# Edge-sum stage on bf16 matmuls: each fp32 edge piece split into three bf16 parts by the Vector and Scalar engines, with new hand-off semaphores and reused SBUF

A Trainium2 kernel in raw Bass, reviewed for correctness before it was run.

## The reference

~~~python
import numpy as np
import jax
import jax.numpy as jnp
def _softmax(x, axis=-1):
    return jax.nn.softmax(x, axis=axis)
def _gelu(x):
    return jax.nn.gelu(x, approximate=True)
def _silu(x):
    return jax.nn.silu(x)
def _sigmoid(x):
    return jax.nn.sigmoid(x)
def _layernorm(x, axis=-1, eps=1e-05):
    m = jnp.mean(x, axis=axis, keepdims=True)
    v = jnp.var(x, axis=axis, keepdims=True)
    return (x - m) / jnp.sqrt(v + eps)
def _scatter_add(tgt, idx, src, axis=0):
    return tgt.at[idx].add(src)
def _segment_sum(src, seg, n):
    return jax.ops.segment_sum(src, seg, n)
kernel_name = 'mk_gnn_ffn_d1_gnn_r32_bfd571'
def setup_inputs(seed: int=0):
    np.random.seed(seed)
    _w = jnp.asarray
    def _rec_inputs():
        import jax
        import jax.numpy as jnp
        _gk = jax.random.key(seed)
        x = -0.0003713 + 1 * jax.random.normal(jax.random.fold_in(_gk, 1), (3125, 256), jnp.float32)
        src = jax.random.randint(jax.random.fold_in(_gk, 2), (50000,), 0, 3125, jnp.int32)
        dst = jnp.minimum((3125 * jax.random.uniform(jax.random.fold_in(_gk, 3), (50000,)) ** 2.0).astype(jnp.int32), 99999)
        _o = jnp.argsort(dst, stable=True)
        src = src[_o]
        dst = dst[_o]
        edge_attr_32 = 0.000189758 + 1.00013 * jax.random.normal(jax.random.fold_in(_gk, 11), (50000, 32), jnp.float32)
        return (x, src, dst, edge_attr_32)
    x, src, dst, edge_attr_32 = _rec_inputs()
    def _L0_gnn_setup():
        import jax, jax.numpy as jnp
        import numpy as np
        N_NODES = 50000
        N_EDGES = 50000
        IN_CH = 256
        ADAPTER = 64
        EDGE_DIM = 32
        key = jax.random.key(seed)
        ks = jax.random.split(key, 12)
        s = lambda k, shape: jax.random.normal(k, shape, dtype=jnp.float32) * 0.05
        x = jax.random.normal(ks[0], (N_NODES, IN_CH), dtype=jnp.float32)
        edge_index = jax.random.randint(ks[1], (2, N_EDGES), 0, N_NODES, dtype=jnp.int64)
        edge_attr = jax.random.normal(ks[2], (N_EDGES, EDGE_DIM), dtype=jnp.float32)
        return {'x': x, 'edge_index': edge_index, 'edge_attr': edge_attr, 'W_down': s(ks[3], (ADAPTER, IN_CH)), 'b_down': jnp.zeros((ADAPTER,), jnp.float32), 'W_time': s(ks[4], (ADAPTER, EDGE_DIM)), 'b_time': jnp.zeros((ADAPTER,), jnp.float32), 'W_fusion': s(ks[5], (ADAPTER, 2 * ADAPTER)), 'b_fusion': jnp.zeros((ADAPTER,), jnp.float32), 'W_up': s(ks[6], (IN_CH, ADAPTER)), 'b_up': jnp.zeros((IN_CH,), jnp.float32)}
    _L0_gnn_all = _L0_gnn_setup()
    _L0_gnn_in = {k: v for k, v in _L0_gnn_all.items() if k in ('W_down', 'b_down', 'W_time', 'b_time', 'W_fusion', 'b_fusion', 'W_up', 'b_up')}
    del _L0_gnn_all
    def _L0_ffn_setup():
        import jax, jax.numpy as jnp
        import numpy as np
        B, K, D = (512, 16, 256)
        E = 32
        H = int(D * 0.25)
        key = jax.random.key(seed)
        ks = jax.random.split(key, 7)
        d_rs = D ** (-0.5)
        h_rs = H ** (-0.5)
        x = jax.random.normal(ks[0], (B, K, D), dtype=jnp.float32)
        router_w = jax.random.uniform(ks[1], (E, D), jnp.float32, -d_rs, d_rs)
        router_b = jax.random.uniform(ks[2], (E,), jnp.float32, -d_rs, d_rs)
        W1 = jax.random.uniform(ks[3], (E, D, H), jnp.float32, -h_rs, h_rs)
        b1 = jax.random.uniform(ks[4], (E, H), jnp.float32, -h_rs, h_rs)
        W2 = jax.random.uniform(ks[5], (E, H, D), jnp.float32, -d_rs, d_rs)
        b2 = jax.random.uniform(ks[6], (E, D), jnp.float32, -d_rs, d_rs)
        return {'x': x, 'router_w': router_w, 'router_b': router_b, 'W1': W1, 'b1': b1, 'W2': W2, 'b2': b2}
    _L0_ffn_all = _L0_ffn_setup()
    _L0_ffn_in = {k: v for k, v in _L0_ffn_all.items() if k in ('router_w', 'router_b', 'W1', 'b1', 'W2', 'b2')}
    del _L0_ffn_all
    return {'x': x, 'src': src, 'dst': dst, 'edge_attr_32': edge_attr_32, 'L0_gnn_W_down': _L0_gnn_in['W_down'], 'L0_gnn_b_down': _L0_gnn_in['b_down'], 'L0_gnn_W_time': _L0_gnn_in['W_time'], 'L0_gnn_b_time': _L0_gnn_in['b_time'], 'L0_gnn_W_fusion': _L0_gnn_in['W_fusion'], 'L0_gnn_b_fusion': _L0_gnn_in['b_fusion'], 'L0_gnn_W_up': _L0_gnn_in['W_up'], 'L0_gnn_b_up': _L0_gnn_in['b_up'], 'L0_ffn_router_w': _L0_ffn_in['router_w'], 'L0_ffn_router_b': _L0_ffn_in['router_b'], 'L0_ffn_W1': _L0_ffn_in['W1'], 'L0_ffn_b1': _L0_ffn_in['b1'], 'L0_ffn_W2': _L0_ffn_in['W2'], 'L0_ffn_b2': _L0_ffn_in['b2']}
def reference(x, src, dst, edge_attr_32, L0_gnn_W_down, L0_gnn_b_down, L0_gnn_W_time, L0_gnn_b_time, L0_gnn_W_fusion, L0_gnn_b_fusion, L0_gnn_W_up, L0_gnn_b_up, L0_ffn_router_w, L0_ffn_router_b, L0_ffn_W1, L0_ffn_b1, L0_ffn_W2, L0_ffn_b2):
    import jax
    import jax.numpy as jnp
    def _L0_gnn_ref(x, edge_index, edge_attr, W_down, b_down, W_time, b_time, W_fusion, b_fusion, W_up, b_up):
        import jax, jax.numpy as jnp
        import numpy as np
        N_NODES = 50000
        N_EDGES = 50000
        IN_CH = 256
        ADAPTER = 64
        EDGE_DIM = 32
        n = x.shape[0]
        node_feat = jax.nn.relu(x @ W_down.T + b_down)
        time_feat = jax.nn.relu(edge_attr @ W_time.T + b_time)
        src = edge_index[0]
        sums = jax.ops.segment_sum(time_feat, src, num_segments=n)
        counts = jax.ops.segment_sum(jnp.ones((time_feat.shape[0],), jnp.float32), src, num_segments=n)
        node_time_feat = sums / jnp.maximum(counts, 1.0)[:, None]
        combined = jnp.concatenate([node_feat, node_time_feat], axis=-1)
        fused = jax.nn.relu(combined @ W_fusion.T + b_fusion)
        out = fused @ W_up.T + b_up
        return x + out
    def _L0_ffn_ref(x, router_w, router_b, W1, b1, W2, b2):
        import jax, jax.numpy as jnp
        import numpy as np
        B, K, D = (512, 16, 256)
        E = 32
        H = int(D * 0.25)
        xf = x.reshape(-1, D)
        logits = xf @ router_w.T + router_b
        idx = jnp.argmax(logits, axis=-1)
        w1t = jnp.take(W1, idx, axis=0)
        h = jnp.einsum('nd,ndh->nh', xf, w1t) + jnp.take(b1, idx, axis=0)
        h = jax.nn.relu(h)
        w2t = jnp.take(W2, idx, axis=0)
        out = jnp.einsum('nh,nhd->nd', h, w2t) + jnp.take(b2, idx, axis=0)
        out = jax.nn.relu(out)
        return out.reshape(x.shape)
    edge_index = jnp.stack([src, dst])
    x = x + _L0_gnn_ref(_layernorm(x, axis=-1), edge_index, edge_attr_32, L0_gnn_W_down, L0_gnn_b_down, L0_gnn_W_time, L0_gnn_b_time, L0_gnn_W_fusion, L0_gnn_b_fusion, L0_gnn_W_up, L0_gnn_b_up)
    x = x + _L0_ffn_ref(_layernorm(x, axis=-1)[None], L0_ffn_router_w, L0_ffn_router_b, L0_ffn_W1, L0_ffn_b1, L0_ffn_W2, L0_ffn_b2)[0]
    return x
_drawn_inputs = setup_inputs
def setup_inputs(seed=0):
    import zlib
    import numpy as np
    out = dict(_drawn_inputs(seed))
    spreads = {'L0_gnn_b_down': (0.0, 0.8),
     'L0_gnn_b_time': (0.0, 2.0),
     'L0_gnn_b_fusion': (0.0, 0.395),
     'L0_gnn_b_up': (0.0, 0.1)}
    factors = {'edge_attr_32': 8.0, 'L0_gnn_W_time': 8.0, 'L0_ffn_b1': 8.0, 'L0_ffn_b2': 4.568}
    for name, (base, spread) in spreads.items():
        noise = np.random.default_rng([zlib.crc32(name.encode()), seed]).standard_normal(out[name].shape)
        drawn = base * np.exp(spread * noise) if base else spread * noise
        out[name] = jnp.asarray(drawn.astype(out[name].dtype))
    for name, factor in factors.items():
        out[name] = (out[name] * factor).astype(out[name].dtype)
    return out
~~~

## The kernel before

This version passed the check below.

Parts that the change does not touch are left out, as marked.

~~~python
from contextlib import ExitStack
import numpy as np
import concourse.bass as bass
from concourse import mybir
P = 128
NODES, CH, EDGES, ED = 3125, 256, 50000, 32
AD = 64
EXPERTS = 32
NB = -(-NODES // P)
CHUNKS, PAIRS, BATCH = 7, 4, 7
CT = PAIRS * 2 * BATCH
ET = CHUNKS * CT
GRP, GRPS = 4, 5
PIECE = GRPS * GRP
ST = PAIRS * PIECE
assert ET * P >= EDGES and ST >= CT + NB - 1 and ST <= P
ROW = AD + 2
PER_BANK, SLOT = 7, 72
BANK = 512
XT = NB + EXPERTS - 1
PRE = 5
NG = NB // PRE
PRE_HALVES = range(0, 2), range(2, PRE)
assert NB % PRE == 0
UP = AD + EXPERTS + 1
RING = 8
TROW = CH + 2
NO_NODE = NB * P - 1
assert NO_NODE >= NODES
EPS = 1e-5
f32, bf16, i32, u32 = mybir.dt.float32, mybir.dt.bfloat16, mybir.dt.int32, mybir.dt.uint32
ALU, ACT = mybir.AluOpType, mybir.ActivationFunctionType
AXX = mybir.AxisListType.X
ds = bass.ds
class Count:
    def __init__(self, eng, sem):
        self.eng, self.sem, self.n = eng, sem, 0
    def after(self, ins):
        ins.then_inc(self.sem, 1)
        self.n = self.n + 1
        self.eng.wait_ge(self.sem, self.n)
    def loop(self, i, start, stop, steps, body):
        n0 = self.n
# ... lines 44 to 47 left out
def program(nc, x, src, attr_3, attr_1, wd_t, bd, wt_t, bt, wf_t, bf, wu_t, bu, wu_b, rw_t, rb, w1, b1, w2, b2, out):
    ctx = ExitStack()
    with ctx:
        def sb(name, shape, dt=f32):
            return ctx.enter_context(nc.sbuf_tensor(name, shape, dt))
        def sem(name):
            return ctx.enter_context(nc.semaphore(name))
        edges_sorted = nc.dram_tensor("edges_sorted", (CHUNKS * P * ST, ROW), f32, kind="Internal").ap()
        tokens = nc.dram_tensor("tokens", (NB * P, TROW), f32, kind="Internal").ap()
# ... lines 57 to 62 left out
        part_i = sb("part_i", [P, 1], i32)
        part = sb("part", [P, 1])
        slot_w = sb("slot_w", [P, NB])
        empty_row = sb("empty_row", [P, PIECE * ROW])
        zrow = sb("zrow", [1, BANK], bf16)
        blocks_left = sb("blocks_left", [P, NB])
# ... lines 69 to 79 left out
        pos_i = sb("pos_i", [P, CT], i32)
        pos_h = sb("pos_h", [P, CT], i32)
        pos_l = sb("pos_l", [P, CT], i32)
        cend = sb("cend", [P, EXPERTS + 1])
        cnt = sb("cnt", [P, EXPERTS])
        nt_i = sb("nt_i", [P, EXPERTS], i32)
        nt = sb("nt", [P, EXPERTS])
        tend = sb("tend", [P, EXPERTS])
        base = sb("base", [P, EXPERTS])
        le = sb("le", [P, EXPERTS])
        off = sb("off", [P, 1])
        attr_sb = sb("attr_sb", [3 * ED + 1, 2, 3 * P])
        ring = sb("ring", [P, 2, BATCH * ROW])
        idx_ring = sb("idx_ring", [P, 2, BATCH], u32)
        edges_sb = sb("edges_sb", [P, 2, PIECE * ROW])
        node_oh = sb("node_oh", [P, GRPS, GRP * P])
        wd_sb = sb("wd_sb", [P, 2, AD + EXPERTS])
        bd_sb = sb("bd_sb", [AD, 1])
        wt_sb = sb("wt_sb", [3 * ED + 1, 3 * AD])
        wt1_sb = sb("wt1_sb", [ED + 1, AD])
        wf_sb = sb("wf_sb", [P, AD])
        bf_sb = sb("bf_sb", [AD, 1])
        wu_sb = sb("wu_sb", [UP, CH + 2 * EXPERTS])
        wub_sb = sb("wub_sb", [P, 2, UP])
        rw_sb = sb("rw_sb", [P, 2, EXPERTS])
        rwc = wd_sb[:, :, AD:AD + EXPERTS]
        rb_sb = sb("rb_sb", [P, EXPERTS])
        b1_sb = sb("b1_sb", [P, EXPERTS * AD])
        w1_sb = sb("w1_sb", [P, EXPERTS * 2 * AD])
        w2_sb = sb("w2_sb", [AD + 1, EXPERTS * CH])
        token = sb("token", [P, NB, TROW])
        xs = token[:, :, 0:CH]
        nrm = sb("nrm", [P, PRE, CH])
        tmean = sb("tmean", [P, NB * AD])
        combT = sb("combT", [P, NB * P])
        stats = sb("stats", [P, PRE, 6])
        mv5 = sb("mv5", [P, PRE, 2])
        mv = sb("mv", [P, NB, 2])
        rstd = sb("rstd", [P, NB])
        gain = sb("gain", [P, NB])
        rcount = sb("rcount", [P, NB])
        xT = sb("xT", [P, 3, 2 * P])
        lgT_all = sb("lgT_all", [P, NB * P])
        lgT = lgT_all[0:AD + EXPERTS, :]
        fT = sb("fT", [UP, PRE * P])
        hT = sb("hT", [AD + 1, 2 * P])
        parts = sb("parts", [P, NB, 2 * EXPERTS])
        logits_sb = parts[:, :, EXPERTS:2 * EXPERTS]
        top = sb("top", [P, NB])
# ... lines 129 to 136 left out
        sums = ctx.enter_context(nc.psum_tensor("sums", [P, 4 * BANK], f32))
        tfp = ctx.enter_context(nc.psum_tensor("tfp", [P, 2 * BANK], f32))
        trp = ctx.enter_context(nc.psum_tensor("trp", [P, BANK], f32))
        mmp = ctx.enter_context(nc.psum_tensor("mmp", [P, BANK], f32))
        banks = [sums[:, k * BANK:(k + 1) * BANK] for k in range(4)]
        tf_p = [tfp[:, h * BANK:(h + 1) * BANK] for h in range(2)]
        HALF = PRE * P // 2
# ... lines 144 to 151 left out
        res_p = [b[:, 0:CH] for b in banks[0:2]]
        slots = sums[:, :].rearrange("p (k c) -> p k c", k=4)
        before_p, total_p, table_p = mmp[:, 0:EXPERTS], mmp[:, 64:64 + EXPERTS], mmp[0:1, 128:256]
        consts = sem("consts")
        ones_set = sem("ones_set")
        src_in, x_in, gw_in, mw_in, late_in = sem("src_in"), sem("x_in"), sem("gw_in"), sem("mw_in"), sem("late_in")
        cleared = sem("cleared")
        wt_zero, wu_zero = sem("wt_zero"), sem("wu_zero")
        attr_in = [sem(f"attr_in{h}") for h in range(2)]
        tf_done = [sem(f"tf_done{h}") for h in range(2)]
        ring_ready = [sem(f"ring_ready{h}") for h in range(2)]
        scattered = [sem(f"scattered{h}") for h in range(2)]
        edges_in = [sem(f"edges_in{h}") for h in range(2)]
        oh_ready = [sem(f"oh_ready{r}") for r in range(GRPS)]
        oh_used = [sem(f"oh_used{r}") for r in range(GRPS)]
        dve_step, act_step, pe_step, pool_step = sem("dve_step"), sem("act_step"), sem("pe_step"), sem("pool_step")
        cnt_ready, cnt_sum, off_ready, off_row, table_ready, rows_ready = (
            sem("cnt_ready"), sem("cnt_sum"), sem("off_ready"), sem("off_row"), sem("table_ready"), sem("rows_ready"))
        var_ready, std_ready, xn_ready = sem("var_ready"), sem("std_ready"), sem("xn_ready")
        tr_done, tr_copied, nf_done, nf_ready = sem("tr_done"), sem("tr_copied"), sem("nf_done"), sem("nf_ready")
        mean_ready, mt_done, mt_copied, fu_done, fu_ready, up_done, x1_ready = (
            sem("mean_ready"), sem("mt_done"), sem("mt_copied"), sem("fu_done"), sem("fu_ready"), sem("up_done"), sem("x1_ready"))
        tok_built, tok_normed, tok_out = sem("tok_built"), sem("tok_normed"), sem("tok_out")
        rw_summed, rwc_ready, wur_done, wur_ready = sem("rw_summed"), sem("rwc_ready"), sem("wur_done"), sem("wur_ready")
        lg_kept, lg_ready = sem("lg_kept"), sem("lg_ready")
        oh_built, perm_summed, perm_ready = sem("oh_built"), sem("perm_summed"), sem("perm_ready")
        tok_loaded = [sem(f"tok_loaded{h}") for h in range(RING)]
        tok_tr, tok_trc, hid_done, hid_ready, ht_done, ht_ready, o_done, o_ready = (
            sem("tok_tr"), sem("tok_trc"), sem("hid_done"), sem("hid_ready"), sem("ht_done"), sem("ht_ready"),
            sem("o_done"), sem("o_ready"))
        stored = [sem(f"stored{h}") for h in range(RING)]
        started = {f: 1 for f in (*ring_ready, tr_copied, nf_ready, tr_done, fu_ready, x1_ready, up_done,
                                  mt_done, lg_kept, lg_ready)}
        started |= {f: 2 for f in oh_used}
        def settled(eng):
            eng.sem_inc(passed[eng.engine], 1)
        passed = {eng.engine: sem(f"passed_{name}") for name, eng in
                  (("dve", nc.vector), ("pool", nc.gpsimd), ("pe", nc.tensor))}
        def expert_steps(eng, step, group=None, after=3):
            def steps(t, n=RING):
                for r in range(n):
                    if r % 4 == 0:
                        values = (group(t + r),) if group else ()
                    step(t + r, r, *values)
            steps(0)
            steps(RING)
            with eng.Fori(2, XT // RING) as m:
                steps(m * RING)
            steps(XT, after)
        AHEAD = 3
        def due(s, i):
            return not isinstance(s, int) or 2 * PAIRS <= s * PAIRS + i + AHEAD < PAIRS * CHUNKS
        LATE = 4 + 4 * 3
        block = ctx.enter_context(nc.Block())
        @block.sync
        def _(sp):
            sp.dma_start(src_i[:, :], src.rearrange("(p t) -> p t", p=P)).then_inc(src_in, 16)
            def clear(c, i):
                dst = edges_sorted[:, :].rearrange("(c p j) f -> c p (j f)", c=CHUNKS, p=P)
                sp.dma_start(dst[ds(c, 1), :, i * PIECE * ROW:(i + 1) * PIECE * ROW].rearrange("o p n -> (o p) n"),
                             empty_row[:, :]).then_inc(cleared, 16)
            def attributes(q, first=False):
                for h in range(2):
                    if not first:
                        sp.wait_ge(tf_done[h], q)
                    sp.dma_start(attr_sb[0:3 * ED, h, 0:2 * P], attr_3[:, ds((2 * q + h) * 2 * P, 2 * P)]).then_inc(attr_in[h], 16)
                    sp.dma_start(attr_sb[0:ED, h, 2 * P:3 * P], attr_1[:, ds((2 * q + h) * P, P)]).then_inc(attr_in[h], 16)
            def load_piece(c, i):
                if i == 0:
                    for h in range(2):
                        sp.wait_ge(scattered[h], BATCH * 16 * PAIRS * (c + 1))
                sp.wait_ge(oh_used[-1], 1 + PAIRS * c + i)
                sp.dma_start(edges_sb[:, i % 2, :], edges_sorted[:, :].rearrange("(c p j) f -> c p (j f)", c=CHUNKS, p=P)
                             [ds(c, 1), :, i * PIECE * ROW:(i + 1) * PIECE * ROW].rearrange("o p n -> (o p) n")
                             ).then_inc(edges_in[i % 2], 16)
            attributes(0, first=True)
            sp.wait_ge(wt_zero, 1)
            sp.wait_ge(consts, 1)
            for i in range(PAIRS):
                clear(0, i)
            for k in range(3):
                sp.dma_start(wt_sb[k * ED:(k + 1) * ED, k * AD:(k + 1) * AD], wt_t).then_inc(gw_in, 16)
                sp.dma_start(wt_sb[3 * ED:3 * ED + 1, k * AD:(k + 1) * AD], bt).then_inc(gw_in, 16)
            sp.dma_start(wt1_sb[0:ED, :], wt_t).then_inc(gw_in, 16)
            sp.dma_start(wt1_sb[ED:ED + 1, :], bt).then_inc(gw_in, 16)
            sp.dma_start(xs[:, :, :], x.rearrange("(b p) c -> p b c", p=P)).then_inc(x_in, 16)
            sp.dma_start(wd_sb[:, :, 0:AD], wd_t.rearrange("(k p) n -> p k n", p=P)).then_inc(mw_in, 16)
# ... lines 239 to 254 left out
            sp.dma_start(bf_sb[:, :], bf).then_inc(late_in, 16)
            sp.dma_start(rb_sb[:, :], rb.to_broadcast([P, EXPERTS])).then_inc(late_in, 16)
            sp.dma_start(b1_sb[:, :], b1.to_broadcast([P, EXPERTS * AD])).then_inc(late_in, 16)
            def stage(s, ahead=None):
                for i in range(PAIRS):
# ... lines 260 to 294 left out
        def _(pool):
            for freed, n in started.items():
                pool.sem_inc(freed, n)
            pool.memset(empty_row[:, :].rearrange("p (j f) -> p j f", f=ROW)[:, :, 0:ROW - 1], 0.0).then_inc(pool_step, 1)
            pool.memset(zrow[:, :], 0.0).then_inc(pool_step, 1)
            pool.wait_ge(pool_step, 2)
            pool.memset(empty_row[:, :].rearrange("p (j f) -> p j f", f=ROW)[:, :, ROW - 1:ROW], -1.0).then_inc(consts, 1)
            pool.iota(iota_i[:, :], pattern=[[1, P]], base=0, channel_multiplier=0).then_inc(consts, 1)
            pool.iota(part_i[:, :], pattern=[[1, 1]], base=0, channel_multiplier=1).then_inc(consts, 1)
# ... lines 304 to 310 left out
            with pool.Fori(0, CHUNKS) as s:
                pool.wait_ge(cleared, 16 * PAIRS * (s + 1))
                settled(pool)
                with pool.Fori(0, PAIRS) as i:
                    for h in range(2):
                        pool.wait_ge(ring_ready[h], 1 + 3 * (PAIRS * s + i + 1))
                        settled(pool)
                        for j in range(BATCH):
                            pool.indirect_dma_start(
                                edges_sorted[:, :], bass.IndirectOffsetOnAxis(ap=idx_ring[:, h, j:j + 1], axis=0),
                                ring[:, h, j * ROW:(j + 1) * ROW], None).then_inc(scattered[h], 16)
            pool.wait_ge(perm_ready, 1)
            pool.wait_ge(tok_out, 16 * NG)
# ... lines 324 to 338 left out
        def _(act):
            def batches(q, first=False, between=lambda h: None):
                for h in range(2):
                    act.wait_ge(tf_done[h], q + 1)
                    if not first:
                        act.wait_ge(scattered[h], BATCH * 16 * q)
                    r = ring[:, h, :].rearrange("p (j f) -> p j f", f=ROW)
                    act.activation(r[:, :, 0:AD], tfp[:, h * BANK:h * BANK + BATCH * AD].rearrange("p (j f) -> p j f", f=AD),
                                   ACT.Relu).then_inc(ring_ready[h], 1)
                    act.activation(r[:, :, ROW - 1], lo[:, ds((2 * q + h) * BATCH, BATCH)], ACT.Copy).then_inc(ring_ready[h], 1)
                    act.activation(idx_ring[:, h, :], rows_i[:, ds((2 * q + h) * BATCH, BATCH)], ACT.Copy
                                   ).then_inc(ring_ready[h], 1)
                    between(h)
# ... lines 352 to 358 left out
            def prepare_group(g):
                def norm(r):
                    act.wait_ge(tr_done, 1 + g * PRE + r + 1)
                    act.activation(xT[:, r % 3, :], trp[:, 0:2 * P], ACT.Copy).then_inc(tr_copied, 1)
                def features(r):
                    b = g * PRE + r
                    act.wait_ge(nf_done, b + 1)
                    act.activation(combT[0:AD, ds(b * P, P)], nf_p[0:AD, :], ACT.Relu, bias=bd_sb[:, 0:1]).then_inc(nf_ready, 1)
                    act.activation(lgT[AD:AD + EXPERTS, ds(b * P, P)], nf_p[AD:AD + EXPERTS, :], ACT.Copy).then_inc(lg_kept, 1)
                def half(h):
                    if h == 0:
                        norm(0)
                    for r in PRE_HALVES[h]:
                        if r + 1 < PRE:
                            norm(r + 1)
                        features(r)
                return half
            batches(0, first=True)
            batches(1)
            stdev(NG, slice(0, NB))
            act.wait_ge(mw_in, 16 * 6)
            with act.Fori(2, PAIRS) as i:
                batches(i, between=prepare_group(i - 2))
            act.wait_ge(rows_ready, 2)
            batches(PAIRS, between=prepare_group(2))
            batches(PAIRS + 1, between=prepare_group(3))
            batches(PAIRS + 2, between=prepare_group(4))
            batches(PAIRS + 3)
            act.wait_ge(rows_ready, 3)
            batches(2 * PAIRS)
            with act.Fori(2, CHUNKS - 1) as s:
                with act.Fori(0, PAIRS - 1) as i:
                    batches(PAIRS * s + i + 1)
                act.wait_ge(rows_ready, s + 2)
                batches(PAIRS * (s + 1))
            with act.Fori(PAIRS * (CHUNKS - 1) + 1, PAIRS * CHUNKS) as q:
                batches(q)
            act.wait_ge(late_in, 16 * LATE)
            act.wait_ge(lg_kept, 1 + NB)
            def means_transposed(g):
                act.wait_ge(mt_done, 1 + g + 1)
                act.activation(combT[AD:P, ds(g * PRE * P, 4 * P)], tf_p[0][0:AD, :], ACT.Copy).then_inc(mt_copied, 1)
                act.activation(combT[AD:P, ds((g * PRE + 4) * P, P)], tf_p[1][0:AD, 0:P], ACT.Copy).then_inc(mt_copied, 1)
            def fused(g):
                act.wait_ge(fu_done, g + 1)
                act.wait_ge(up_done, 1 + PRE * g)
                act.activation(fT[AD:AD + EXPERTS, :], lgT[AD:AD + EXPERTS, ds(g * (PRE * P), PRE * P)], ACT.Copy).then_inc(fu_ready, 1)
                for k, half in enumerate(fused_p):
                    act.activation(fT[0:AD, k * HALF:(k + 1) * HALF], half, ACT.Relu, bias=bf_sb[:, 0:1]).then_inc(fu_ready, 1)
            means_transposed(0)
            fused(0)
            means_transposed(1)
            with act.Fori(1, NG - 1) as g:
# ... lines 412 to 417 left out
            def step(t, r):
                h = r % 2
                if not (isinstance(t, int) and t >= XT):
                    act.wait_ge(tok_tr, t + 1)
                    if not (isinstance(t, int) and t < 2):
                        act.wait_ge(hid_done, t - 1)
                    act.activation(xT[:, h, :], tok_p[h], ACT.Copy).then_inc(tok_trc, 1)
                j = t - 2
                if not (isinstance(t, int) and (j < 0 or j >= XT)):
# ... lines 427 to 432 left out
        def _(dve):
            st = Count(dve, dve_step)
            V = nc.vector
# ... lines 436 to 440 left out
            V.memset(attr_sb[ED:ED + 1, :, 2 * P:3 * P], 1.0).then_inc(dve_step, 1)
            V.memset(ring[:, :, :].rearrange("p h (j f) -> p h j f", f=ROW)[:, :, :, AD], 1.0).then_inc(dve_step, 1)
            V.memset(hT[AD:AD + 1, :], 1.0).then_inc(dve_step, 1)
            V.memset(epsb[:, :], EPS).then_inc(dve_step, 1)
            V.memset(cend[:, 0:1], 0.0).then_inc(dve_step, 1)
            V.memset(slot_w[:, :], float(SLOT)).then_inc(dve_step, 1)
            V.tensor_copy(iota[:, :], iota_i[:, :]).then_inc(dve_step, 1)
            V.tensor_copy(part[:, :], part_i[:, :]).then_inc(dve_step, 1)
            st.n = 10
            dve.wait_ge(dve_step, st.n)
# ... lines 451 to 453 left out
            V.tensor_scalar(blocks_left[:, :], iota[:, 0:NB], -1.0, float(NB - 1), ALU.mult, ALU.add).then_inc(ones_set, 1)
            V.tensor_scalar(parts_left[:, :], part[:, :], -1.0, float(P - 1), ALU.mult, ALU.add).then_inc(ones_set, 1)
            V.tensor_scalar(from_last[:, :], iota[:, 0:EXPERTS], -1.0, float(EXPERTS), ALU.mult, ALU.add).then_inc(ones_set, 1)
            dve.wait_ge(src_in, 16)
# ... lines 458 to 461 left out
            flat = lambda a: a.rearrange("p b t -> p (b t)")
            def ranking(key, n, w, c, row_of, weight, last, table_out):
                oh = flat(onehot[:, :, :])[:, 0:w * n].rearrange("p (b t) -> p b t", t=n)
                cu = flat(cum[:, :, :])[:, 0:w * n].rearrange("p (b t) -> p b t", t=n)
                def count():
# ... lines 467 to 471 left out
                    st.after(V.tensor_copy(cend[:, 1:w + 1], cu[:, :, n - 1]))
                    V.tensor_tensor(cnt[:, 0:w], cend[:, 1:w + 1], cend[:, 0:w], ALU.subtract).then_inc(cnt_ready, 1)
                def place():
                    dve.wait_ge(cnt_sum, c + 1)
                    st.after(V.tensor_scalar(nt_i[:, 0:w], total_p[:, 0:w], float(P - 1), None, ALU.add))
# ... lines 477 to 491 left out
                def tabulate():
                    dve.wait_ge(off_row, c + 1)
                    V.tensor_scalar(table_out, table_p, last, None, ALU.min).then_inc(table_ready, 1)
                return count, place, tabulate
            def rank_edges(c):
                def rows():
                    st.after(V.tensor_copy(pos_i[:, :], pos[:, 0:CT]))
                    st.after(V.tensor_scalar(pos_h[:, :], pos_i[:, :], 7, None, ALU.logical_shift_right))
                    st.after(V.tensor_scalar(pos_l[:, :], pos_i[:, :], P - 1, None, ALU.bitwise_and))
                    st.after(V.tensor_scalar(pos_l[:, :], pos_l[:, :], float(ST), None, ALU.mult))
                    st.after(V.tensor_tensor(pos[:, 0:CT], pos_l[:, :], pos_h[:, :], ALU.add))
                    V.tensor_tensor(rows_i[:, ds(c * CT, CT)], pos[:, 0:CT], chunk_base[:, ds(c, 1)].to_broadcast([P, CT]),
                                    ALU.add).then_inc(rows_ready, 1)
                return ranking(blk[:, ds(c * CT, CT)], CT, NB, c, rows, slot_w[:, :], float(4 * BANK),
                               table[0:1, ds(c, 1), :].rearrange("a o t -> a (o t)"))
            st.after(V.tensor_scalar(chunk_base[:, :], iota[:, 0:CHUNKS], float(P * ST), None, ALU.mult))
# ... lines 508 to 543 left out
            def normed(to, b, ready):
                xb = xs[:, ds(b, 1), :].rearrange("p o c -> p (o c)")
                V.tensor_scalar(to, xb, mv[:, ds(b, 1), 0], rstd[:, ds(b, 1)], ALU.subtract, ALU.mult).then_inc(ready, 1)
                return xb
            with dve.Fori(0, NG) as g:
                def norm(g):
                    dve.wait_ge(tr_done, 1 + PRE * g)
                    for r in range(PRE):
                        normed(nrm[:, r, :], PRE * g + r, xn_ready)
                    dve.wait_ge(xn_ready, PRE * g + PRE)
                    group = xs[:, ds(PRE * g, PRE), :]
                    st.after(V.tensor_tensor(group, group, nrm[:, :, :], ALU.add))
                st.loop(g, 0, NG, 1, norm)
            for part_of_it in rank_edges(2):
                part_of_it()
            def node_onehots(c, i):
                n = PAIRS * c + i
                dve.wait_ge(edges_in[i % 2], 16 * (PAIRS // 2 * c + i // 2 + 1))
                for r in range(GRPS):
                    dve.wait_ge(oh_used[r], 2 + n)
                    rows = edges_sb[:, i % 2, r * GRP * ROW:(r + 1) * GRP * ROW].rearrange("p (j f) -> p j f", f=ROW)
                    V.tensor_tensor(node_oh[:, r, :].rearrange("p (j n) -> p j n", n=P),
                                    rows[:, :, ROW - 1:ROW].to_broadcast([P, GRP, P]),
                                    iota[:, :].rearrange("p (o n) -> p o n", o=1).to_broadcast([P, GRP, P]),
                                    ALU.is_equal).then_inc(oh_ready[r], 1)
            with dve.Fori(1, CHUNKS - 2) as s:
                def mid(s):
                    parts = rank_edges(s + 2)
                    for i in range(PAIRS):
                        node_onehots(s - 1, i)
                        if i < len(parts):
                            parts[i]()
                st.loop(s, 1, CHUNKS - 2, steps, mid)
            for c in range(CHUNKS - 3, CHUNKS):
                for i in range(PAIRS):
                    node_onehots(c, i)
            for r in range(GRPS):
                dve.wait_ge(oh_used[r], 2 + PAIRS * CHUNKS)
            dve.wait_ge(nf_ready, 1 + NB)
            for k in range(4):
                a, z = k * PER_BANK, min(NB, (k + 1) * PER_BANK)
                sl = slots[:, k, 0:(z - a) * SLOT].rearrange("p (b f) -> p b f", f=SLOT)
                st.after(V.tensor_scalar(rcount[:, a:z], sl[:, :, AD], 1.0, None, ALU.max))
            st.after(V.reciprocal(rcount[:, :], rcount[:, :]))
            for k in range(4):
                a, z = k * PER_BANK, min(NB, (k + 1) * PER_BANK)
                sl = slots[:, k, 0:(z - a) * SLOT].rearrange("p (b f) -> p b f", f=SLOT)
                V.tensor_tensor(tmean[:, a * AD:z * AD].rearrange("p (b f) -> p b f", f=AD), sl[:, :, 0:AD],
                                         rcount[:, a:z].rearrange("p (b o) -> p b o", o=1).to_broadcast([P, z - a, AD]),
                                         ALU.mult).then_inc(mean_ready, 1)
            def add_group(g):
# ... lines 595 to 604 left out
            def route_group(g):
                blocks = ds(PRE * g, PRE)
                lg = parts[:, blocks, EXPERTS:2 * EXPERTS]
                by_block = lambda a: a[:, blocks].rearrange("p (b o) -> p b o", o=1).to_broadcast([P, PRE, EXPERTS])
                by_expert = lambda a: a[:, :].rearrange("p (o e) -> p o e", o=1).to_broadcast([P, PRE, EXPERTS])
                dve.wait_ge(std_ready, 1 + g + 1)
                st.after(V.reciprocal(rstd[:, blocks], rstd[:, blocks]))
# ... lines 612 to 626 left out
            ROUTE_STEPS = 10
# ... lines 628 to 636 left out
            def tokens_of_tiles():
# ... lines 638 to 645 left out
                dve.wait_ge(oh_built, 1)
                V.tensor_tensor(first, first, in_tile(blocks_left).to_broadcast([P, NB, XT]), ALU.mult).then_inc(oh_built, 1)
                for g in range(NG):
                    a = g * PRE
# ... lines 650 to 657 left out
            st.after(V.tensor_scalar(perm_f[:, :], perm_p[:, 0:XT], -float(P), float(NO_NODE), ALU.mult, ALU.add))
            V.tensor_tensor(perm[:, :], perm_f[:, :], perm_p[:, XT:2 * XT], ALU.subtract).then_inc(perm_ready, 1)
            dve.wait_ge(late_in, 16 * LATE)
            dve.wait_ge(tr_done, 1 + NB)
            dve.wait_ge(table_ready, CHUNKS + 1)
            def tile_expert(t):
# ... lines 664 to 666 left out
                _, e = nc.values_load_multi_w_load_instructions(
                    table[0:1, CHUNKS, ds(first, n)], engines=[mybir.EngineType.DVE], min_val=0, max_val=EXPERTS - 1,
                    skip_runtime_bounds_check_because="clamped to the last expert")
                lead = t - first if fixed else 2
                return {k - lead: v for k, v in enumerate(e)}
            def step(t, r, expert):
                fixed = isinstance(t, int)
                if not (fixed and t >= XT):
# ... lines 675 to 677 left out
                    V.tensor_scalar(nrm[:, r % 4, :], tok_in[:, r, 0:CH], tok_in[:, r, CH:CH + 1], tok_in[:, r, CH + 1:CH + 2],
                                    ALU.subtract, ALU.mult).then_inc(tok_normed, 1)
                j = t - 2
                if not (fixed and (j < 0 or j >= XT)):
# ... lines 682 to 695 left out
        def _(pe):
            T = nc.tensor
            def rank_sums(c, w):
                pe.wait_ge(cnt_ready, c + 1)
                T.matmul(before_p[:, 0:w], before[:, :], cnt[:, 0:w], start=True, stop=True)
                T.matmul(total_p[:, 0:w], ones[:, :], cnt[:, 0:w], start=True, stop=True).then_inc(cnt_sum, 1)
            def rank_row(c):
                pe.wait_ge(off_ready, c + 1)
                T.matmul(table_p, off[:, 0:1], ident[:, :], start=True, stop=True).then_inc(off_row, 1)
            def time_features(q, between=lambda h: None):
                for h in range(2):
                    pe.wait_ge(attr_in[h], 32 * (q + 1))
                    pe.wait_ge(ring_ready[h], 1 + 3 * q)
                    for a in range(2):
                        T.matmul(tf_p[h][:, a * 3 * AD:(a + 1) * 3 * AD], attr_sb[:, h, a * P:(a + 1) * P], wt_sb[:, :],
                                 start=True, stop=True)
                    last = T.matmul(tf_p[h][:, 6 * AD:7 * AD], attr_sb[0:ED + 1, h, 2 * P:3 * P], wt1_sb[:, :],
                                    start=True, stop=True)
                    last.then_inc(tf_done[h], 1)
                    between(h)
            def reduce_piece(c, i):
                pe.wait_ge(edges_in[i % 2], 16 * (PAIRS // 2 * c + i // 2 + 1))
                for r in range(GRPS):
                    t0 = i * PIECE + r * GRP
                    _, place = nc.values_load_multi_w_load_instructions(
                        table[0:1, ds(c, 1), t0:t0 + GRP].rearrange("a o t -> a (o t)"), engines=[mybir.EngineType.PE],
                        min_val=0, max_val=3 * BANK + 4 * SLOT,
                        skip_runtime_bounds_check_because="a sum of slot widths up to the spare slot")
                    pe.wait_ge(oh_ready[r], c * PAIRS + i + 1)
                    for j in range(GRP):
                        a = (r * GRP + j) * ROW
                        last = T.matmul(sums[:, ds(place[j], AD + 1)], node_oh[:, r, j * P:(j + 1) * P],
                                        edges_sb[:, i % 2, a:a + AD + 1], start=False, stop=True, skip_group_check=True)
                    last.then_inc(oh_used[r], 1)
            pe.wait_ge(consts, 5)
            pe.wait_ge(ones_set, 1)
            pe.wait_ge(gw_in, 16 * 8)
            rank_sums(0, NB)
            rank_row(0)
            time_features(0)
            rank_sums(1, NB)
            rank_row(1)
            time_features(1)
            pe.wait_ge(mw_in, 16 * 6)
            def prepare_group(g):
                def transposed(r):
                    b = g * PRE + r
                    pe.wait_ge(xn_ready, b + 1)
                    pe.wait_ge(tr_copied, 1 + b)
                    for k in range(2):
                        last = T.transpose(trp[:, k * P:(k + 1) * P], nrm[:, r, k * P:(k + 1) * P], ident[:, :])
                    last.then_inc(tr_done, 1)
                def features(r):
                    b = g * PRE + r
# ... lines 750 to 752 left out
                    for k in range(2):
                        last = T.matmul(nf_p, wd_sb[:, k, :], xT[:, r % 3, k * P:(k + 1) * P], start=(k == 0), stop=(k == 1))
                    last.then_inc(nf_done, 1)
                def half(h):
                    if h == 0:
                        transposed(0)
                    for r in PRE_HALVES[h]:
                        if r + 1 < PRE:
                            transposed(r + 1)
                        features(r)
                return half
            for k in range(2):
                last = T.matmul(rw_sum, ones[:, :], rw_sb[:, k, :], start=(k == 0), stop=(k == 1))
            last.then_inc(rw_summed, 1)
            time_features(2)
            pe.wait_ge(rwc_ready, 2)
            for k in range(2):
                last = T.matmul(wur_p, wub_sb[:, k, :], rwc[:, k, :], start=(k == 0), stop=(k == 1))
            last.then_inc(wur_done, 1)
            with pe.Fori(0, PRE - 1) as g:
                time_features(g + 3, between=prepare_group(g))
# ... lines 774 to 782 left out
            for k in range(4):
                T.matmul(slots[:, k, :], zrow[:, 0:P], zrow[:, :], start=True, stop=True)
            def stage(s, ranks=True):
                for i in range(PAIRS):
                    if due(s, i):
# ... lines 788 to 804 left out
            def mean_rows(g):
# ... lines 806 to 811 left out
                for r in range(PRE):
                    to = tf_p[r // 4][0:AD, r % 4 * P:(r % 4 + 1) * P]
                    a = (PRE * g + r) * AD
                    last = T.transpose(to, tmean[:, a:a + AD], ident[:, :])
                last.then_inc(mt_done, 1)
            def fuse(g):
                pe.wait_ge(mt_copied, 2 * g + 2)
                pe.wait_ge(fu_ready, 1 + 3 * g)
                for k in range(2):
                    last = T.matmul(fused_p[k], wf_sb[:, :], combT[:, ds(g * (PRE * P) + k * HALF, HALF)], start=True, stop=True)
                last.then_inc(fu_done, 1)
            def up(g):
                pe.wait_ge(mean_ready, 4)
                pe.wait_ge(fu_ready, 1 + 3 * g + 3)
                for r in range(PRE):
# ... lines 827 to 829 left out
                    if r == PRE - 1 and g < NG - 1:
                        pe.wait_ge(mt_copied, 2 * (g + 2))
                    T.matmul(up_p[r], fT[:, r * P:(r + 1) * P], wu_sb[:, :], start=True, stop=True).then_inc(up_done, 1)
            mean_rows(0)
            for g in range(NG - 1):
# ... lines 835 to 843 left out
            for b in range(NB):
                if b % PRE == 0:
                    pe.wait_ge(oh_built, 2 + b // PRE + 1)
                last = T.matmul(perm_p, place_oh[:, b * P:(b + 1) * P], lefts[:, b, :, :].rearrange("p k t -> p (k t)"),
                                start=(b == 0), stop=(b == NB - 1))
            last.then_inc(perm_summed, 1)
            pe.wait_ge(perm_ready, 1)
            pe.wait_ge(table_ready, CHUNKS + 1)
# ... lines 852 to 860 left out
            def step(t, r, expert):
                fixed = isinstance(t, int)
                h, o = r % 2, (r + 1) % 2
                if not (fixed and t >= XT):
# ... lines 865 to 867 left out
                    for k in range(2):
                        last = T.transpose(tok_p[h][:, k * P:(k + 1) * P], nrm[:, r % 4, k * P:(k + 1) * P], ident[:, :])
                    last.then_inc(tok_tr, 1)
                j = t - 1
                if not (fixed and (j < 0 or j >= XT)):
# ... lines 873 to 876 left out
                    for k in range(2):
                        last = T.matmul(hid_p[o], xT[:, o, k * P:(k + 1) * P], w1_sb[:, ds(e * (2 * AD) + k * AD, AD)],
                                 start=(k == 0), stop=(k == 1))
                    last.then_inc(hid_done, 1)
                j = t - 2
                if not (fixed and (j < 0 or j >= XT)):
# ... lines 883 to 896 left out
_ARGS = ["x", "src", "attr_3", "attr_1", "wd_t", "bd", "wt_t", "bt", "wf_t", "bf", "wu_t", "bu", "wu_b", "rw_t", "rb", "w1", "b1", "w2", "b2"]
def kernel(**inputs):
# ... lines 899 to 927 left out
    for name in _ARGS:
        maps[f"{name}_dram"] = arrays[name]
        aps.append(nc.dram_tensor(f"{name}_dram", arrays[name].shape, mybir.dt.from_np(arrays[name].dtype),
                                  kind="ExternalInput").ap())
    out = nc.dram_tensor("out_dram", (NODES, CH), f32, kind="ExternalOutput").ap()
# ... lines 933 to 936 left out
~~~

## The change

The segment sum multiplies a one-hot matrix by sorted edge rows, and did so with fp32 operands. The change makes the one-hot bf16 and writes every edge feature as a sum of three bf16 parts (the rounded value, the rounded remainder, and what is left), so the TensorEngine runs bf16 matmuls while PSUM still collects essentially fp32 values. The Vector engine makes the parts for the first six chunks. For the last chunk the Scalar engine, finished with its batches, makes the two rounding copies. `tmean` moves into `edges_sb`, which is idle by then, to pay for the new buffers.

~~~diff
--- before.py
+++ after.py
@@ -91,9 +91,10 @@
         attr_sb = sb("attr_sb", [3 * ED + 1, 2, 3 * P])
         ring = sb("ring", [P, 2, BATCH * ROW])
         idx_ring = sb("idx_ring", [P, 2, BATCH], u32)
         edges_sb = sb("edges_sb", [P, 2, PIECE * ROW])
-        node_oh = sb("node_oh", [P, GRPS, GRP * P])
+        node_oh = sb("node_oh", [P, GRPS, GRP * P], bf16)
+        split = [sb(f"split{k}", [P, 2, PIECE * w], bf16) for k, w in enumerate((AD + 1, AD, AD))]
         wd_sb = sb("wd_sb", [P, 2, AD + EXPERTS])
         bd_sb = sb("bd_sb", [AD, 1])
         wt_sb = sb("wt_sb", [3 * ED + 1, 3 * AD])
         wt1_sb = sb("wt1_sb", [ED + 1, AD])
@@ -109,9 +110,9 @@
         w2_sb = sb("w2_sb", [AD + 1, EXPERTS * CH])
         token = sb("token", [P, NB, TROW])
         xs = token[:, :, 0:CH]
         nrm = sb("nrm", [P, PRE, CH])
-        tmean = sb("tmean", [P, NB * AD])
+        tmean = edges_sb[:, :, :].rearrange("p h n -> p (h n)")[:, 0:NB * AD]
         combT = sb("combT", [P, NB * P])
         stats = sb("stats", [P, PRE, 6])
         mv5 = sb("mv5", [P, PRE, 2])
         mv = sb("mv", [P, NB, 2])
@@ -163,8 +164,10 @@
         scattered = [sem(f"scattered{h}") for h in range(2)]
         edges_in = [sem(f"edges_in{h}") for h in range(2)]
         oh_ready = [sem(f"oh_ready{r}") for r in range(GRPS)]
         oh_used = [sem(f"oh_used{r}") for r in range(GRPS)]
+        part_ready = [sem(f"part_ready{k}") for k in range(3)]
+        left_ready = sem("left_ready")
         dve_step, act_step, pe_step, pool_step = sem("dve_step"), sem("act_step"), sem("pe_step"), sem("pool_step")
         cnt_ready, cnt_sum, off_ready, off_row, table_ready, rows_ready = (
             sem("cnt_ready"), sem("cnt_sum"), sem("off_ready"), sem("off_row"), sem("table_ready"), sem("rows_ready"))
         var_ready, std_ready, xn_ready = sem("var_ready"), sem("std_ready"), sem("xn_ready")
@@ -181,9 +184,9 @@
             sem("o_done"), sem("o_ready"))
         stored = [sem(f"stored{h}") for h in range(RING)]
         started = {f: 1 for f in (*ring_ready, tr_copied, nf_ready, tr_done, fu_ready, x1_ready, up_done,
                                   mt_done, lg_kept, lg_ready)}
-        started |= {f: 2 for f in oh_used}
+        started |= {f: 2 for f in (*oh_used, part_ready[2])}
         def settled(eng):
             eng.sem_inc(passed[eng.engine], 1)
         passed = {eng.engine: sem(f"passed_{name}") for name, eng in
                   (("dve", nc.vector), ("pool", nc.gpsimd), ("pe", nc.tensor))}
@@ -200,8 +203,14 @@
             steps(XT, after)
         AHEAD = 3
         def due(s, i):
             return not isinstance(s, int) or 2 * PAIRS <= s * PAIRS + i + AHEAD < PAIRS * CHUNKS
+        def piece_parts(i):
+            rows = edges_sb[:, i % 2, :].rearrange("p (j f) -> p j f", f=ROW)
+            return rows, rows[:, :, 0:AD], [part[:, i % 2, :].rearrange("p (j f) -> p j f", j=PIECE) for part in split]
+        def piece_is_in(eng, c, i):
+            eng.wait_ge(edges_in[i % 2], 16 * (PAIRS // 2 * c + i // 2 + 1))
+            eng.wait_ge(oh_used[-1], 1 + PAIRS * c + i)
         LATE = 4 + 4 * 3
         block = ctx.enter_context(nc.Block())
         @block.sync
         def _(sp):
@@ -219,9 +228,9 @@
             def load_piece(c, i):
                 if i == 0:
                     for h in range(2):
                         sp.wait_ge(scattered[h], BATCH * 16 * PAIRS * (c + 1))
-                sp.wait_ge(oh_used[-1], 1 + PAIRS * c + i)
+                sp.wait_ge(part_ready[2], 1 + PAIRS * c + i)
                 sp.dma_start(edges_sb[:, i % 2, :], edges_sorted[:, :].rearrange("(c p j) f -> c p (j f)", c=CHUNKS, p=P)
                              [ds(c, 1), :, i * PIECE * ROW:(i + 1) * PIECE * ROW].rearrange("o p n -> (o p) n")
                              ).then_inc(edges_in[i % 2], 16)
             attributes(0, first=True)
@@ -392,8 +401,15 @@
                 act.wait_ge(rows_ready, s + 2)
                 batches(PAIRS * (s + 1))
             with act.Fori(PAIRS * (CHUNKS - 1) + 1, PAIRS * CHUNKS) as q:
                 batches(q)
+            for i in range(PAIRS):
+                n = PAIRS * (CHUNKS - 1) + i
+                rows, feats, into = piece_parts(i)
+                piece_is_in(act, CHUNKS - 1, i)
+                act.activation(into[0], rows[:, :, 0:AD + 1], ACT.Copy).then_inc(part_ready[0], 1)
+                act.wait_ge(left_ready, n + 1)
+                act.activation(into[1], feats, ACT.Copy).then_inc(part_ready[1], 1)
             act.wait_ge(late_in, 16 * LATE)
             act.wait_ge(lg_kept, 1 + NB)
             def means_transposed(g):
                 act.wait_ge(mt_done, 1 + g + 1)
@@ -555,29 +571,38 @@
                     st.after(V.tensor_tensor(group, group, nrm[:, :, :], ALU.add))
                 st.loop(g, 0, NG, 1, norm)
             for part_of_it in rank_edges(2):
                 part_of_it()
-            def node_onehots(c, i):
+            def take_piece(c, i, alone=True):
                 n = PAIRS * c + i
-                dve.wait_ge(edges_in[i % 2], 16 * (PAIRS // 2 * c + i // 2 + 1))
+                rows, feats, into = piece_parts(i)
+                piece_is_in(dve, c, i)
+                if alone:
+                    V.tensor_copy(into[0], rows[:, :, 0:AD + 1]).then_inc(part_ready[0], 1)
+                dve.wait_ge(part_ready[0], n + 1)
+                V.tensor_tensor(feats, feats, into[0][:, :, 0:AD], ALU.subtract).then_inc(left_ready, 1)
+                if alone:
+                    dve.wait_ge(left_ready, n + 1)
+                    V.tensor_copy(into[1], feats).then_inc(part_ready[1], 1)
                 for r in range(GRPS):
                     dve.wait_ge(oh_used[r], 2 + n)
-                    rows = edges_sb[:, i % 2, r * GRP * ROW:(r + 1) * GRP * ROW].rearrange("p (j f) -> p j f", f=ROW)
                     V.tensor_tensor(node_oh[:, r, :].rearrange("p (j n) -> p j n", n=P),
-                                    rows[:, :, ROW - 1:ROW].to_broadcast([P, GRP, P]),
+                                    rows[:, r * GRP:(r + 1) * GRP, ROW - 1:ROW].to_broadcast([P, GRP, P]),
                                     iota[:, :].rearrange("p (o n) -> p o n", o=1).to_broadcast([P, GRP, P]),
                                     ALU.is_equal).then_inc(oh_ready[r], 1)
+                dve.wait_ge(part_ready[1], n + 1)
+                V.tensor_tensor(into[2], feats, into[1], ALU.subtract).then_inc(part_ready[2], 1)
             with dve.Fori(1, CHUNKS - 2) as s:
                 def mid(s):
                     parts = rank_edges(s + 2)
                     for i in range(PAIRS):
-                        node_onehots(s - 1, i)
+                        take_piece(s - 1, i)
                         if i < len(parts):
                             parts[i]()
                 st.loop(s, 1, CHUNKS - 2, steps, mid)
             for c in range(CHUNKS - 3, CHUNKS):
                 for i in range(PAIRS):
-                    node_onehots(c, i)
+                    take_piece(c, i, alone=c < CHUNKS - 1)
             for r in range(GRPS):
                 dve.wait_ge(oh_used[r], 2 + PAIRS * CHUNKS)
             dve.wait_ge(nf_ready, 1 + NB)
             for k in range(4):
@@ -713,20 +738,21 @@
                                     start=True, stop=True)
                     last.then_inc(tf_done[h], 1)
                     between(h)
             def reduce_piece(c, i):
-                pe.wait_ge(edges_in[i % 2], 16 * (PAIRS // 2 * c + i // 2 + 1))
+                pe.wait_ge(part_ready[2], 2 + PAIRS * c + i + 1)
                 for r in range(GRPS):
                     t0 = i * PIECE + r * GRP
                     _, place = nc.values_load_multi_w_load_instructions(
                         table[0:1, ds(c, 1), t0:t0 + GRP].rearrange("a o t -> a (o t)"), engines=[mybir.EngineType.PE],
                         min_val=0, max_val=3 * BANK + 4 * SLOT,
                         skip_runtime_bounds_check_because="a sum of slot widths up to the spare slot")
                     pe.wait_ge(oh_ready[r], c * PAIRS + i + 1)
                     for j in range(GRP):
-                        a = (r * GRP + j) * ROW
-                        last = T.matmul(sums[:, ds(place[j], AD + 1)], node_oh[:, r, j * P:(j + 1) * P],
-                                        edges_sb[:, i % 2, a:a + AD + 1], start=False, stop=True, skip_group_check=True)
+                        for part, w in zip(split, (AD + 1, AD, AD)):
+                            a = (r * GRP + j) * w
+                            last = T.matmul(sums[:, ds(place[j], w)], node_oh[:, r, j * P:(j + 1) * P],
+                                            part[:, i % 2, a:a + w], start=False, stop=True, skip_group_check=True)
                     last.then_inc(oh_used[r], 1)
             pe.wait_ge(consts, 5)
             pe.wait_ge(ones_set, 1)
             pe.wait_ge(gw_in, 16 * 8)
~~~

## The check

The check is the build for the chip, then a run in the instruction-level simulator with its race detector on. The run must end, and the outputs must be finite and agree with the reference within bounds. The ways it can end:

A. it passes
B. a data race: two accesses to the same memory (SBUF, PSUM or DRAM) that nothing orders, a PSUM bank conflict among them
C. a semaphore race: a wait that different increments can meet, or an increment or clear that is not ordered with a wait and can change what the wait sees
D. deadlock or hang: instructions wait on each other for ever, whether the build finds the cycle, the simulator stops, or the run times out
E. NaN or inf turns up in an output or on the way
F. wrong values: finite, but they differ from the reference by more than the check allows
G. a read of memory that was never written or still holds another tile's data, or an access out of bounds
H. the build refuses the kernel: no space, an operand or instruction that the hardware rules do not allow, or a check of the builder such as low-precision accumulation
I. the chip stops the program with an error

## The review, before the run

Pieces are numbered n = 4c + i, from 0 to 27. `i % 2` equals `n % 2`, so both two-half buffers alternate correctly.

**edges_sb.** The load of piece n waits `part_ready[2] >= 1 + n`. With a start value of 2, this means the last subtract of piece n-2 is done. All Vector reads of that half come earlier in the same in-order queue, and Scalar reads reach that subtract through `part_ready[0]` and `part_ready[1]`. The one-hot reads rely on Vector completing in order, with no wait of their own. The in-place subtract touches columns 0 to 63, while the one-hots read column 65. Safe.

**split.** Writers wait `oh_used[-1] >= 1 + n`, so the TensorEngine has finished pieces up to n-2. The TensorEngine waits `part_ready[2] >= n + 3`, which is the start value 2 plus n+1 pieces. Safe.

**node_oh.** The waits are unchanged: `oh_used[r] >= 2 + n` before the write and `oh_ready[r]` before the read.

**tmean.** It needs 1600 of the 2640 elements of `edges_sb`. It is written after `oh_used[r] >= 30` on all five semaphores, so every load, read and subtract has ended.

**Deadlock.** Piece n on Vector needs the TensorEngine only up to n-1. The TensorEngine at n needs Vector at n. Scalar's four pieces follow its last `batches`, and no earlier work needs them. No cycle found.

**PSUM and numerics.** The zeroing matmul sets the written bits on all four banks, and `start=False` then accumulates. The widths 65, 64, 64 count the edge column once. The remainders are exact in fp32, and a count of 1.0 is exact in bf16. Only the order of rounding changes.

**Space.** `node_oh` saves 5120 bytes, `tmean` saves 6400, and the parts cost 15440. The net cost is 3920 bytes per partition; the omitted allocations prevent a full sum.

**Semaphores with two producers.** `left_ready` is incremented by Vector alone. `part_ready[1]` passes from Vector to Scalar at piece 24, but Scalar first waits `left_ready >= 25`, so Vector is past piece 23. `part_ready[2]` has a start increment followed by Vector, in the pattern `oh_used` already used.

`part_ready[0]` is different, and deserves the least trust. Vector increments it for pieces 0 to 23 and Scalar for 24 to 27. At piece 23 Vector runs `V.tensor_copy(into[0], rows[:, :, 0:AD + 1]).then_inc(part_ready[0], 1)` and then `dve.wait_ge(part_ready[0], n + 1)`, a wait for 24.

Beyond Scalar's earlier waits, its increment for piece 24 is held back only by `piece_is_in(act, CHUNKS - 1, 0)`:
- `edges_in[0] >= 208` means load 24 is in. That load waits `part_ready[2] >= 25`, which covers pieces 0 to 22.
- `oh_used[-1] >= 25` also covers pieces 0 to 22.

Load 24 also waits for chunk 6 to be scattered. That leads back to `time_features(27)`, which by `AHEAD` and `due` belongs beside piece 20. Nothing in this chain includes piece 23 on Vector.

So 23 increments are certain. The 24th may be Vector's own copy of piece 23 or Scalar's copy of piece 24. If it is Scalar's, the wait opens before Vector's copy has finished. The in-place subtract then reads `into[0]` and overwrites `feats` with no order against that copy.

Actual timing hides this. Scalar must wait for the TensorEngine to finish piece 22, which is probably after Vector's copy, so the values would come out right. A detector that judges order rather than observed timing should object. Later pieces are safe, because Scalar passes `left_ready >= n + 1` before its next increment. The older code shown gives a semaphore a second producer only for the start value, which is ordered ahead.

Chances: A 31%, B 9%, C 49%, D 2%, E 1%, F 2%, G 1%, H 4%, I 1%.

Forecast: C

## The result

The version failed with a semaphore race.

~~~text
SemaphoreRace: Activation (I-1430) increments semaphore 130:part_ready0 from 24 to 25 and is not ordered after DVE (I-2438)'s wait for it >= 24, which can be met by DVE (I-2436) (incremented it to 24) and also by this update: on hardware the wait may pass after either.
~~~

## The repair

A later version passed the same check. Against the failing version:

~~~diff
--- before.py
+++ after.py
@@ -160,18 +160,19 @@
         wt_zero, wu_zero = sem("wt_zero"), sem("wu_zero")
         attr_in = [sem(f"attr_in{h}") for h in range(2)]
         tf_done = [sem(f"tf_done{h}") for h in range(2)]
         ring_ready = [sem(f"ring_ready{h}") for h in range(2)]
         scattered = [sem(f"scattered{h}") for h in range(2)]
         edges_in = [sem(f"edges_in{h}") for h in range(2)]
         oh_ready = [sem(f"oh_ready{r}") for r in range(GRPS)]
         oh_used = [sem(f"oh_used{r}") for r in range(GRPS)]
         part_ready = [sem(f"part_ready{k}") for k in range(3)]
+        last_part = [sem(f"last_part{k}") for k in range(2)]
         left_ready = sem("left_ready")
         dve_step, act_step, pe_step, pool_step = sem("dve_step"), sem("act_step"), sem("pe_step"), sem("pool_step")
         cnt_ready, cnt_sum, off_ready, off_row, table_ready, rows_ready = (
             sem("cnt_ready"), sem("cnt_sum"), sem("off_ready"), sem("off_row"), sem("table_ready"), sem("rows_ready"))
         var_ready, std_ready, xn_ready = sem("var_ready"), sem("std_ready"), sem("xn_ready")
         tr_done, tr_copied, nf_done, nf_ready = sem("tr_done"), sem("tr_copied"), sem("nf_done"), sem("nf_ready")
         mean_ready, mt_done, mt_copied, fu_done, fu_ready, up_done, x1_ready = (
             sem("mean_ready"), sem("mt_done"), sem("mt_copied"), sem("fu_done"), sem("fu_ready"), sem("up_done"), sem("x1_ready"))
         tok_built, tok_normed, tok_out = sem("tok_built"), sem("tok_normed"), sem("tok_out")
@@ -400,21 +401,21 @@
                     batches(PAIRS * s + i + 1)
                 act.wait_ge(rows_ready, s + 2)
                 batches(PAIRS * (s + 1))
             with act.Fori(PAIRS * (CHUNKS - 1) + 1, PAIRS * CHUNKS) as q:
                 batches(q)
             for i in range(PAIRS):
                 n = PAIRS * (CHUNKS - 1) + i
                 rows, feats, into = piece_parts(i)
                 piece_is_in(act, CHUNKS - 1, i)
-                act.activation(into[0], rows[:, :, 0:AD + 1], ACT.Copy).then_inc(part_ready[0], 1)
+                act.activation(into[0], rows[:, :, 0:AD + 1], ACT.Copy).then_inc(last_part[0], 1)
                 act.wait_ge(left_ready, n + 1)
-                act.activation(into[1], feats, ACT.Copy).then_inc(part_ready[1], 1)
+                act.activation(into[1], feats, ACT.Copy).then_inc(last_part[1], 1)
             act.wait_ge(late_in, 16 * LATE)
             act.wait_ge(lg_kept, 1 + NB)
             def means_transposed(g):
                 act.wait_ge(mt_done, 1 + g + 1)
                 act.activation(combT[AD:P, ds(g * PRE * P, 4 * P)], tf_p[0][0:AD, :], ACT.Copy).then_inc(mt_copied, 1)
                 act.activation(combT[AD:P, ds((g * PRE + 4) * P, P)], tf_p[1][0:AD, 0:P], ACT.Copy).then_inc(mt_copied, 1)
             def fused(g):
                 act.wait_ge(fu_done, g + 1)
                 act.wait_ge(up_done, 1 + PRE * g)
@@ -572,30 +573,35 @@
                 st.loop(g, 0, NG, 1, norm)
             for part_of_it in rank_edges(2):
                 part_of_it()
             def take_piece(c, i, alone=True):
                 n = PAIRS * c + i
                 rows, feats, into = piece_parts(i)
                 piece_is_in(dve, c, i)
                 if alone:
                     V.tensor_copy(into[0], rows[:, :, 0:AD + 1]).then_inc(part_ready[0], 1)
-                dve.wait_ge(part_ready[0], n + 1)
+                    dve.wait_ge(part_ready[0], n + 1)
+                else:
+                    dve.wait_ge(last_part[0], i + 1)
                 V.tensor_tensor(feats, feats, into[0][:, :, 0:AD], ALU.subtract).then_inc(left_ready, 1)
                 if alone:
                     dve.wait_ge(left_ready, n + 1)
                     V.tensor_copy(into[1], feats).then_inc(part_ready[1], 1)
                 for r in range(GRPS):
                     dve.wait_ge(oh_used[r], 2 + n)
                     V.tensor_tensor(node_oh[:, r, :].rearrange("p (j n) -> p j n", n=P),
                                     rows[:, r * GRP:(r + 1) * GRP, ROW - 1:ROW].to_broadcast([P, GRP, P]),
                                     iota[:, :].rearrange("p (o n) -> p o n", o=1).to_broadcast([P, GRP, P]),
                                     ALU.is_equal).then_inc(oh_ready[r], 1)
-                dve.wait_ge(part_ready[1], n + 1)
+                if alone:
+                    dve.wait_ge(part_ready[1], n + 1)
+                else:
+                    dve.wait_ge(last_part[1], i + 1)
                 V.tensor_tensor(into[2], feats, into[1], ALU.subtract).then_inc(part_ready[2], 1)
             with dve.Fori(1, CHUNKS - 2) as s:
                 def mid(s):
                     parts = rank_edges(s + 2)
                     for i in range(PAIRS):
                         take_piece(s - 1, i)
                         if i < len(parts):
                             parts[i]()
                 st.loop(s, 1, CHUNKS - 2, steps, mid)
~~~

## Which parts matter

Each of these was run through the same check:

- only the part of the repair at lines 169 to 169 (from `left_ready = sem("left_ready")`) of the failing version: failed with a semaphore race, as before
- the repair without its part at lines 409 to 411 (from `act.activation(into[0], rows[:, :, 0:AD + 1], ACT.Copy).then_inc(part_`) of the failing version: failed with a semaphore race, as before
- the repair without its part at lines 581 to 581 (from `dve.wait_ge(part_ready[0], n + 1)`) of the failing version: deadlocked ("DeadlockException: Deadlock detected! / simulate(): machine quiescent with 13 timeline(s) still parked — deadlock: /   core 0 I-1432: parked on SemWait { wait: SyncWait { sync_type: semaphore, id: 135, ant_name: Some("left_ready"), wait_mode: sem_ge_imm, wait_value: Some(25), wait_reg: None }, receive_overhead_ns: 8 }")
- the repair without its part at lines 592 to 592 (from `dve.wait_ge(part_ready[1], n + 1)`) of the failing version: deadlocked ("DeadlockException: Deadlock detected! / simulate(): machine quiescent with 7 timeline(s) still parked — deadlock: /   core 0 I-1437: parked on SemWait { wait: SyncWait { sync_type: semaphore, id: 135, ant_name: Some("left_ready"), wait_mode: sem_ge_imm, wait_value: Some(26), wait_reg: None }, receive_overhead_ns: 8 }")

## Why

**The fault.** `part_ready[0]` had two producers in the failing version. With pieces numbered n = 4c + i, Vector raised it for pieces 0 to 23, in `V.tensor_copy(into[0], rows[:, :, 0:AD + 1]).then_inc(part_ready[0], 1)`. Scalar raised it for pieces 24 to 27, in `act.activation(into[0], rows[:, :, 0:AD + 1], ACT.Copy).then_inc(part_ready[0], 1)`. Where either producer's increment may come first and would meet the count, a wait on it cannot tell whose increment it saw.

**The arithmetic.** At piece 23 (c = 5, i = 3) Vector issues its copy and then `dve.wait_ge(part_ready[0], n + 1)`, a wait for 24. Scalar's first increment is for piece 24. The last waits before it, after those of Scalar's batches, are the two in `piece_is_in(act, CHUNKS - 1, i)` with i = 0:

- `oh_used[-1]` must reach 1 + 24 = 25. It starts at 2, so this covers 23 pieces, 0 to 22.
- `edges_in[0]` must reach 16 × 13 = 208, so load 24 has landed. That load waited for `part_ready[2]` at 25, which again covers pieces 0 to 22.

Neither reaches piece 23 on Vector. The count may therefore go from 23 to 24 by Vector's copy of piece 23 or by Scalar's copy of piece 24. In the run Vector's came first, so the tool reports Scalar's update "from 24 to 25" as "not ordered after" Vector's wait for 24. The earlier waits, those of the batches among them, depend in part on lines left out above; the message shows that they supply no order either.

**What cures it.** Scalar now increments `last_part[0]` and `last_part[1]`, and Vector waits for those when `alone` is false. `part_ready[0]` is left to Vector, and each `last_part` semaphore to Scalar. This is a cure: the wait for 24 can be met only by Vector's own 24th increment. It does not merely silence the check.

**What the runs of parts decide.**

- Declaring `last_part` alone leaves the race. It only serves the other lines.
- The repair without lines 409 to 411 still races, although Vector's last-chunk waits have moved. Within this repair, the change at lines 409 to 411 is therefore needed to remove the race.
- Without the change at line 581, Scalar makes its first copy of piece 24 and then parks at `act.wait_ge(left_ready, n + 1)`, for 25. Vector stands earlier in its own piece 24, at a wait for `part_ready[0]` at 25, before the subtract that would raise `left_ready`. No one makes that 25th increment.
- Without the change at line 592, piece 24's subtract runs, and Vector then stops at the wait for `part_ready[1]` at 25. Scalar goes on to piece 25 and parks on `left_ready` at 26, which lies beyond Vector's stop.

The changes at 581 and 592 are thus needed to match the moved increments.

**Not settled.** By the code, `part_ready[1]` was already ordered. Scalar's first increment of it follows `left_ready` at 25, which Vector raises after its piece-23 wait for `part_ready[1]`. Giving only `part_ready[0]` a separate semaphore should then be enough, as should a wait by Scalar for `left_ready` at 24 before its first copy. Neither was run. No run shows wrong values either.

## On a chip

Possibly, in a narrow window: if Scalar's increment came first, Vector's subtract could start without waiting for its own copy, read stale elements of `into[0]` and overwrite `feats` in place, since the Trainium skill's page "VectorE: DVE Perf Modes" says the drain between two Vector instructions does not make a same-engine read after write safe. Scalar must first see load 24 landed and piece 22 finished on the TensorEngine, so Vector's copy would usually be done by then. No chip run is shown; this rests on the code, that page and the tool's words about hardware.

## The review in hindsight

The review was right. The deciding step was to list each new semaphore with its producers and the piece at which production changes hands, and then to compute what Scalar had proved before its first increment: "Nothing in this chain includes piece 23 on Vector." The tool names the same wait, for 24, and the same pair of engines.

The review also separated `part_ready[0]` from `part_ready[1]` by the `left_ready` wait that stands before the second copy and not before the first. It kept the order question apart from the likely timing, which would have pointed to a pass: the run did take the harmless order and was still refused.

One link is softer than it sounds. The place of `time_features(27)` beside piece 20 does not follow from `AHEAD` and `due` alone, because the body of `stage` is left out. The result bears the conclusion out.

## What to carry to other kernels

When work on a counted semaphore passes from one engine to another partway through, write down, for each engine that waits on it, the last wait met by the first engine's increments and prove that the second engine's first increment comes after that wait, or after all the increments which that wait counts. Count the piece each guarding wait really proves, start values included. If the proof falls one piece short, give the second engine its own semaphore and move its increments and the matching waits together: here moving only some of them left the race or caused a deadlock.
